# A change to a kernel

A Trainium2 kernel in Tile. Each change is traced through the code before it is run; then its result is given, and at the end why.

## The inputs

From the reference program:

~~~python
kernel_name = 'mk_xattn_seq_d4_seqx_r8_14e508'
~~~

The reference program's inputs, by name, type and shape:

~~~text
x: float32 [32, 64, 256]
ctx_2048: float32 [32, 64, 256]
mask_BxS2_bf1: bool [32, 64]
mask_BxS2_ik0: int32 [32, 64]
mask_1x1xSxS2_fc1: float32 [1, 1, 64, 64]
mask_Bx1xSxS2_ff1: float32 [32, 1, 64, 64]
L0_xattn_gamma: float32 [64]
L0_xattn_beta: float32 [64]
L0_xattn_Wq: float32 [512, 64]
L0_xattn_bq: float32 [512]
L0_xattn_Wkv: float32 [1024, 64]
L0_xattn_bkv: float32 [1024]
L0_xattn_Wo: float32 [64, 512]
L0_xattn_bo: float32 [64]
L1_xattn_Wq: float32 [256, 256]
L1_xattn_Wk: float32 [256, 256]
L1_xattn_Wv: float32 [256, 256]
L1_xattn_Wo: float32 [256, 256]
L1_xattn_ln_gamma: float32 [256]
L1_xattn_ln_beta: float32 [256]
L1_xattn_gate: float32 [1]
L2_xattn_q_w: float32 [256, 256]
L2_xattn_q_b: float32 [256]
L2_xattn_kv_w: float32 [256, 512]
L2_xattn_kv_b: float32 [512]
L2_xattn_out_w: float32 [256, 256]
L2_xattn_out_b: float32 [256]
L2_xattn_postnorm_w: float32 [256]
L2_xattn_mlp_w1: float32 [256, 1024]
L2_xattn_mlp_b1: float32 [1024]
L2_xattn_mlp_w2: float32 [1024, 256]
L2_xattn_mlp_b2: float32 [256]
L3_xattn_ln1_s: float32 [256]
L3_xattn_ln1_b: float32 [256]
L3_xattn_w_qkv: float32 [256, 768]
L3_xattn_b_qkv: float32 [768]
L3_xattn_w_ao: float32 [256, 256]
L3_xattn_b_ao: float32 [256]
L3_xattn_ln2_s: float32 [256]
L3_xattn_ln2_b: float32 [256]
L3_xattn_w_q: float32 [256, 256]
L3_xattn_b_q: float32 [256]
L3_xattn_w_kv: float32 [256, 512]
L3_xattn_b_kv: float32 [512]
L3_xattn_w_co: float32 [256, 256]
L3_xattn_b_co: float32 [256]
L3_xattn_ln3_s: float32 [256]
L3_xattn_ln3_b: float32 [256]
L3_xattn_w1: float32 [256, 1024]
L3_xattn_b1: float32 [1024]
L3_xattn_w2: float32 [1024, 256]
L3_xattn_b2: float32 [256]
~~~

## The kernel

This version passes the check below. Parts that the changes do not touch are left out, as marked.

~~~python
import random
from contextlib import ExitStack, nullcontext
import concourse.bass as bass
import concourse.tile as tile
from concourse import mybir
from concourse.masks import make_identity
from concourse._compat import with_exitstack
F32 = mybir.dt.float32
F32R = mybir.dt.float32r
BF16 = mybir.dt.bfloat16
I32 = mybir.dt.int32
U8 = mybir.dt.uint8
# ... lines 13 to 15 left out
PSUM = bass.MemoryType.PSUM
P = 128
D = 256
NB = 32
S = 64
# ... lines 21 to 25 left out
BIG = 1.0e30
def f32(ap):
    return ap.bitcast(F32) if ap.dtype == F32R else ap
class View:
# ... lines 30 to 35 left out
    def rearrange(self, *p, **k):
        return self._step("rearrange", p, k)
# ... lines 38 to 47 left out
    def shape(self):
        return self.ap.shape
# ... lines 50 to 54 left out
class Root:
    def __init__(self, slot, tiles, ap, psum):
        self.slot, self.tag, self.tiles, self.bufs, self.psum = slot, slot[1], tiles, len(tiles), psum
        self.at = None
        self.view = View(self, (), ap)
        self.make = None
    def real(self):
        if self.make:
            self.tiles[0], self.at, self.make = self.make(), 0, None
        return self.tiles[self.at]
class Op:
    pass
class Plan:
    RING = {"pj": 40}
    SEED, TIE = 4, 0.5
    def __init__(self, engines):
        self.engines = engines
        self.ops, self.on, self.due, self.extra = [], False, 0.0, []
        self.scratch = None
        self.n = 0
        self.tiles, self.early, self.turns, self.named = {}, {}, {}, {}
        self.chain = None
    def lazy(self, make, shape, dt, psum=False):
        r = Root(("lazy", "lazy"), [None], self.shape(shape, dt), psum)
        r.make = make
        return r.view
    def shape(self, shape, dt):
        if self.scratch is None:
# ... lines 83 to 85 left out
        return self.scratch.dram_tensor(f"s{self.n}", tuple(shape), dt, kind="ExternalInput").ap()
    def write(self, o):
        real = lambda x: x.real() if isinstance(x, View) else x
        getattr(self.engines[o.key], o.method)(*[real(x) for x in o.p], **{k: real(x) for k, x in o.k.items()})
    def tile(self, pool, key, shape, dt, tag, name, bufs, psum=False):
        if psum and not self.on:
            return pool.tile(shape, dt, tag=tag, name=name, bufs=bufs)
        slot = (key, tag)
        tiles = self.tiles.get(slot)
        if tiles is None:
            tiles = self.tiles[slot] = [pool.tile(shape, dt, tag=f"{tag}_{i}", name=f"{tag}_{i}", bufs=1) for i in range(bufs)]
            self.early[slot] = []
        assert tuple(tiles[0].shape) == tuple(shape) and tiles[0].dtype == dt, (slot, shape)
        if not self.on:
            r = Root(slot, tiles, None, psum)
            r.at = self.turns[slot] = (self.turns.get(slot, -1) + 1) % bufs
            self.early[slot] = [x for x in self.early[slot] if x.at != r.at] + [r]
            self.named[tiles[r.at].tensor.name if hasattr(tiles[r.at], "tensor") else tiles[r.at].name] = r
            return r.real()
        return Root(slot, tiles, self.shape(shape, dt), psum).view
    def give(self, key, tag, tiles):
        self.tiles[key, tag], self.early[key, tag] = tiles, []
    def engine(self, key):
        plan = self
        class Engine:
            def __getattr__(self, method):
                f = getattr(plan.engines[key], method)
                def call(*p, **k):
                    if not plan.on and plan.chain is None:
                        return f(*p, **k)
                    o = Op()
                    o.key, o.method, o.p, o.k, o.due, o.extra = key, method, p, k, plan.due, plan.extra
                    plan.extra = []
                    (plan.ops if plan.on else plan.chain).append(o)
# ... lines 120 to 124 left out
    def place(self, x):
        ap = x.ap if isinstance(x, View) else x
        root = x.root if isinstance(x, View) else self.named.get(ap.tensor.name)
        steps = [tuple(s) for s in ap.ap]
        f = 1
        for c in tuple(ap.tensor.shape)[1:]:
# ... lines 131 to 135 left out
    def ends(self, o):
        k = dict(o.k)
        p = list(o.p)
        outs = [p[0]] if p and self.is_ap(p[0]) else []
        rest = p[1:]
        for name, x in k.items():
            if name in ("out", "accum_out"):
                outs.append(x)
            elif self.is_ap(x):
                rest.append(x)
        return outs, [x for x in rest if self.is_ap(x)]
    def cost(self, o):
        outs, ins = o.outs, o.ins
        width = lambda x: max(1, self.size(x))
        w = width(outs[0])
        if o.key == "T":
            if o.method == "transpose":
                return 0.11, 0.25, (1, 1)
            l, r = ins[0], ins[1]
            k_, m_ = l.shape[0], self.size(l)
            rows = 4 if k_ <= 32 else 2 if k_ <= 64 else 1
            cols = 4 if m_ <= 32 else 2 if m_ <= 64 else 1
            n_ = self.size(r)
            if l.dtype == F32:
                return max(n_ * 1.67e-3, 0.1 if rows * cols == 1 else 0) / (rows * cols), 0.3, (rows, cols)
            return max(n_ * 0.418e-3, 0.12 if rows * cols == 1 else 0) / (rows * cols), 0.25, (rows, cols)
        if o.key == "S":
            return 0.64, 2.0, None
        w = max([w] + [width(x) for x in ins])
        out_of_banks = any(isinstance(x, View) and x.root.psum for x in ins)
# ... lines 166 to 173 left out
        if o.key == "A":
            gelu = any(x == AF.Gelu_apprx_tanh for x in o.p)
            exp = any(x == AF.Exp or x == AF.Square for x in o.p)
            t = 0.115 + w * 0.92e-3 + 0.105 * len([x for n, x in o.k.items() if n in ("bias", "scale") and self.is_ap(x)])
# ... lines 178 to 182 left out
        three = len([x for x in ins if width(x) > 1]) > 1
        return 0.1 + w * (2.45e-3 if three and not self.repeats(ins[1]) else 1.95e-3), 0.05, None
    @staticmethod
    def repeats(x):
        ap = x.ap if isinstance(x, View) else x
        return any(s == 0 for s, _ in list(ap.ap)[-1:])
    @staticmethod
    def size(x):
        n = 1
        for c in x.shape[1:]:
# ... lines 193 to 195 left out
        self.on = False
# ... lines 197 to 201 left out
    def link(self):
        atoms, seen = [], {}
        for i, o in enumerate(self.ops):
            o.outs, o.ins = self.ends(o)
# ... lines 206 to 208 left out
            if o.key == "T" and last and last.key == "T" and last.root is root and last.form == form and root is not None:
                at = last
                at.ops.append(o)
                at.time += t
                at.late = late
            else:
# ... lines 215 to 217 left out
                atoms.append(at)
            places = [(self.place(x), True) for x in o.outs] + [(self.place(x), False) for x in o.ins]
            places += [((n, None, 0, 1, 0, 1), True) for n in o.extra]
            for (name, rt, p0, p1, f0, f1), writes in places:
                if rt is not None and rt not in at.roots:
                    at.roots.append(rt)
                acc = seen.setdefault(name, [])
                for b, q0, q1, g0, g1, w in acc:
                    if b is at:
                        continue
                    bank = rt is not None and rt.psum and b.key != at.key
                    if bank or ((writes or w) and p0 < q1 and q0 < p1 and f0 < g1 and g0 < f1):
                        at.before[b] = True
                        b.after[at] = True
                if writes:
                    acc[:] = [x for x in acc if not (p0 <= x[1] and x[2] <= p1 and f0 <= x[3] and x[4] <= f1 and x[0] is not at and not (rt is not None and rt.psum))]
                acc.append((at, p0, p1, f0, f1, writes))
        return atoms
    def order(self, atoms):
        ties = random.Random(self.SEED)
        first, left, queue, turn = {}, {}, {}, {}
        for at in atoms:
            at.takes, at.written = [], False
            for r in at.roots:
                r.__dict__.setdefault("users", []).append(at)
                if r not in first and r.at is None:
                    first[r] = at
                left[r] = left.get(r, 0) + 1
        for r, at in first.items():
            src = [b for b in at.before if b.root is not None and b.root.psum and b.key == "T" and not r.psum] if at.key != "T" else []
            owner = src[-1] if src else at
            r.owner = owner
            owner.takes.append(r)
        for at in atoms:
            for r in at.takes:
                queue.setdefault(r.slot, []).append(r)
        for at in atoms:
            at.takes += [r for r in at.roots if r.at is None and r not in at.takes]
        live = {slot: list(rs) for slot, rs in self.early.items()}
# ... lines 257 to 260 left out
        for at in atoms:
# ... lines 262 to 267 left out
        def slots(at):
# ... lines 269 to 275 left out
            for r in at.takes:
                need.setdefault(r.slot, []).append(r)
            for s, rs in need.items():
                q = queue[s]
                if any(r not in q[:self.RING.get(s[1], 1) + len(rs) - 1] for r in rs):
                    return None
                have = live.setdefault(s, [])
                over = len(have) + len(rs) - rs[0].bufs
# ... lines 284 to 290 left out
        while len(out) < n:
            best = None
            for e, rs in ready.items():
                cand = []
                for at in rs:
                    s = slots(at)
                    if s is None:
                        continue
                    t = max(free[e], at.at, s)
                    if at.form is not None and e == "A" and form.get(e) not in (None, at.form):
                        t += 0.4
                    cand.append((t, at))
                if not cand:
                    continue
                t0 = min(t for t, _ in cand)
                t, at = min(((t, at) for t, at in cand if t <= t0), key=lambda x: (x[1].urgent, x[1].index))
                if best is None or t < best[0]:
                    best = (t, at)
            if best is None:
                stuck = [(k, at.due, at.ops[0].method, [r.slot for r in at.takes]) for k, rs in ready.items() for at in rs]
# ... lines 311 to 315 left out
            if at.form is not None:
                if form.get(e) not in (None, at.form):
                    d += 0.12 if e == "T" else 0.0
                    if e == "A":
                        t += 0.9
                form[e] = at.form
            for r in at.takes:
                have = live[r.slot]
                if len(have) >= r.bufs:
# ... lines 325 to 327 left out
                else:
                    r.at = min(set(range(r.bufs)) - {x.at for x in have})
                have.append(r)
# ... lines 331 to 340 left out
            for b in at.after:
                b.wait -= 1
                b.at = max(b.at, (t + d if b.key == e else end) + 0.06 * (b.key != e))
                if not b.wait:
                    ready[b.key].append(b)
            at.written = True
            out.append(at)
# ... lines 348 to 350 left out
def mk_kernel(ctx: ExitStack, tc: tile.TileContext, a: dict, out: bass.AP):
    nc = tc.nc
    plan = Plan(dict(V=nc.vector, A=nc.scalar, G=nc.gpsimd, T=nc.tensor, S=nc.sync))
    V, A, G, T, SY = [plan.engine(k) for k in "VAGTS"]
# ... lines 355 to 361 left out
    pool = lambda name, bufs=1, **k: ctx.enter_context(tc.tile_pool(name=name, bufs=bufs, **k))
# ... lines 363 to 367 left out
    pcur = {}
    cnt = [0]
    def nm(s):
        cnt[0] += 1
        return f"{s}_{cnt[0]}"
    def ct(shape, dt, tag):
        return const.tile(shape, dt, tag=tag, name=tag)
    def wt(shape, dt, tag, bufs=2):
        if cur["boot"]:
            if tag == "kfm":
                return boot[:, 1024:1536].rearrange("p (k t) -> p k t", t=P)
            if cur["second"] == 2 and tag in ahead:
                return plan.tile(cur["w"], "w", shape, dt, tag, nm(tag), 2)
            o = {"xTh": 0, "xTl": 512, "qfm": 1536 - 512 * cur["second"], "craw": 2048, "z": 2048}.get(tag)
            if o is None:
                return plan.lazy(lambda: small.tile(shape, dt, tag=tag + "b", name=nm(tag), bufs=1), shape, dt)
            v = (bootx if dt == F32R else boot)[:, o:o + 512]
            return v.rearrange("p (k t) -> p k t", k=2)
        return plan.tile(cur["w"], "w", shape, dt, tag, nm(tag), bufs)
    cur = {"w": small, "boot": False, "second": 0}
    scnt = [0]
    def lt(shape, dt, tag, bufs=2):
        return cur["l0"].tile(shape, dt, tag=tag, name=nm(tag), bufs=bufs)
    def ps(tag, bufs):
        if plan.chain is not None:
            return plan.lazy(lambda: pcur["p"].tile([P, 512], F32, tag=tag, name=nm(tag), bufs=bufs), [P, 512], F32, True)
        return plan.tile(pcur["p"], "p", [P, 512], F32, tag, nm(tag), bufs, True)
    def pj():
        if pcur["pj"] == 0:
            return ps("pt", 3)
        return ps("pj", 4)
    def mm(o, l, r, start, stop):
        T.matmul(o, l, r, start=start, stop=stop)
    psl0 = tc.tile_pool(name="psl0", bufs=2, space=PSUM)
    pcur["p"] = psl0.__enter__()
    pcur["pj"] = 0
    ident = ct([P, P], F32, "ident")
    make_identity(nc, ident)
    ones = ct([P, P], F32, "ones")
    G.memset(ones, 1.0)
    avg = ct([P, P], F32, "avg")
    G.memset(avg, 1.0 / P)
    nhalf = ct([P, 16], F32, "nhalf")
    G.memset(nhalf, -0.5)
    vbds = [ct([P, GB, 8, 32], F32, f"vbd{i}") for i in range(4)]
    boot = ct([P, 2560], F32, "boot")
    ahead = {t: [ct([P, 2, D], F32R, f"{t}a{i}") for i in range(2)] for t in ("xTh", "xTl")}
    wraws = [t.rearrange("p (k n) -> p k n", k=2) for t in (boot[:, 1024:1536], boot[:, 1536:2048])]
    cur["raws"], cur["rawn"] = 2, 0
    vec_cols = a["vec_cols"]
    vecs = ct([P, a["vecs"].shape[1]], F32, "vecs")
    def vec(name):
        c, n = vec_cols[name]
        return vecs[:, c:c + n]
    def split(hi, lo, src):
        V.tensor_copy(hi, src)
        V.tensor_tensor(lo, src, f32(hi), ALU.subtract)
    def load_unit(w, key, slot, ap, rows=None, mul=None, biases=(), then=None):
        cur["rawn"] += 1
        if cur["raws"] == 2 or cur["rawn"] % 2:
            raw = plan.tile(wraw, "r", [P, 2, D], F32, "wraw", nm("wraw"), 2)
        else:
            raw = wraws[cur["rawn"] // 2 % (cur["raws"] - 2)]
        SY.dma_start(raw, ap.rearrange("(k p) n -> p k n", p=P))
# ... lines 432 to 434 left out
        t = plan.tile(wpool if slot < NW else cur["w"], "ww", [P, 2, 2, D], F32R, f"w{slot}", nm("w"), 1)
        if rows is not None:
            for k in range(2):
                G.tensor_scalar(raw[:, k], raw[:, k], rows[:, k:k + 1], None, ALU.mult)
        elif mul is not None:
            G.tensor_scalar(raw, raw, mul, None, ALU.mult)
        A.copy(t[:, 0], raw)
        (V if slot < 4 and plan.on else G).tensor_tensor(t[:, 1], raw, f32(t[:, 0]), ALU.subtract)
# ... lines 443 to 446 left out
    def bias_f(dst, bvec, base=None):
        def fn(raw):
            for oc in range(2):
                p_ = pj()
                for k in range(2):
                    mm(p_[:, 0:1], raw[:, k, oc * P:(oc + 1) * P], bvec[:, k:k + 1], k == 0, k == 1)
                if base is not None:
# ... lines 454 to 457 left out
    def load_row(base):
        rr = plan.tile(small, "s", [1, D], F32, "rr", nm("rr"), 1)
        SY.dma_start(rr, base.rearrange("(o n) -> o n", o=1))
        return rr
    def bias_row(dst, bvec, base=None):
        def fn(raw):
            p_ = pj()
            for k in range(2):
                bb = plan.tile(small, "s", [P, P], F32, "bb", nm("bb"), 2)
                V.tensor_copy(bb, bvec[:, k:k + 1].broadcast_to([P, P]))
                mm(p_[:, 0:D], bb, raw[:, k, :], k == 0, k == 1 and base is None)
            if base is not None:
# ... lines 470 to 472 left out
    def spread_row(dst, base):
        p_ = pj()
# ... lines 475 to 478 left out
    def l0_load(pr):
# ... lines 480 to 482 left out
        for t, src in ((xd, x4), (cd, c4)):
            for hf in range(2):
                SY.dma_start(t[hf * 64:hf * 64 + 64], src[pr].rearrange("n c s -> c n s"))
            if pr == 0 and t is xd:
                SY.dma_start(vecs, a["vecs"])
        if pr == 0:
            SY.dma_start(wv0, a["L0_Wv"])
            SY.dma_start(bv0, a["L0_bv8"])
        SY.dma_start(xt, x4[pr].rearrange("n c s -> (n c) s"))
        return xd, cd, xt
    l0c = tc.tile_pool(name="l0c", bufs=1)
    l0cpool = l0c.__enter__()
    c0 = lambda shape, dt, tag: l0cpool.tile(shape, dt, tag=tag, name=tag)
    l0p = tc.tile_pool(name="l0", bufs=2)
    cur["l0"] = l0p.__enter__()
# ... lines 498 to 503 left out
    GT = c0([P, 2, P], F32, "GT")
    MT = c0([P, 512], F32, "MT")
    bT = c0([P, 4], F32, "bT")
    cst0 = ct([P, 1], F32, "cst0")
# ... lines 508 to 513 left out
    def fold_g():
        p_ = pj()
# ... lines 516 to 519 left out
        A.activation(GT.rearrange("p j m -> p (j m)"), p_[:, 0:256], AF.Copy, scale=0.125)
    def bias0():
        p_ = pj()
# ... lines 523 to 526 left out
        A.activation(bT, p_[:, 0:4], AF.Copy, scale=0.125)
    def fold_m():
        p_ = pj()
# ... lines 530 to 532 left out
        A.copy(MT, p_)
    crow = c0([1, P], F32, "crow")
    def const0():
        p_ = pj()
# ... lines 537 to 540 left out
    def const1():
        p_ = pj()
        mm(p_[:, 0:1], crow, ones[0:1, 0:1], True, True)
        V.tensor_tensor(cst0, p_[:, 0:1], vec("L0_bo"), ALU.add)
    row1 = ct([P, D], F32, "row1")
    row2 = ct([P, D], F32, "row2")
    row2m = ct([P, D], F32, "row2m")
    row3a = ct([P, D], F32, "row3a")
    row3c, row3m = row1, row2
    bk1 = ct([P, 2], F32, "bk1")
    bv1 = ct([P, 2], F32, "bv1")
    bq2 = ct([P, 2], F32, "bq2")
    bq3 = ct([P, 2], F32, "bq3")
    bk3 = ct([P, 2], F32, "bk3")
    bv3 = ct([P, 2], F32, "bv3")
    bq3c = ct([P, 2], F32, "bq3c")
    b13 = ct([P, 8], F32, "b13")
    gate = ct([P, 2], F32, "gate")
    gt = ct([P, 1], F32, "gt")
    g1 = vec("L1_ln_gamma")
    def weights1(w):
        return [load_unit(w, "k", 0, a["L1_WkT"], rows=g1, biases=[bias_f(bk1, vec("L1_ln_beta"))]),
                load_unit(w, "v", 1, a["L1_WvT"], rows=g1, biases=[bias_f(bv1, vec("L1_ln_beta"))]),
                load_unit(w, "q", 2, a["L1_WqT"], mul=0.25),
                load_unit(w, "o", 3, a["L1_WoT"], rows=gate, biases=[bias_row(row1, bv1)],
                          then=lambda: V.tensor_scalar(row1, row1, gt, None, ALU.mult))]
    def weights2(w):
        return [load_unit(w, "k", 4, a["L2_wk"]), load_unit(w, "v", 5, a["L2_wv"]),
                load_unit(w, "q", 6, a["L2_q_w"], mul=1.0 / 16, then=lambda: G.tensor_scalar(bq2, vec("L2_q_b"), 1.0 / 16, None, ALU.mult)),
# ... lines 570 to 575 left out
    s1q, s2q = ct([P, 2], F32, "s1q"), ct([P, 2], F32, "s2q")
    def quarter(dst, src):
        G.tensor_scalar(dst, src, 0.25, None, ALU.mult)
        return dst
    def weights3s(w):
        return [load_unit(w, "k", 0, a["L3_wk"], rows=s1, biases=[bias_f(bk3, sb1, vec("L3_bk"))]),
                load_unit(w, "v", 1, a["L3_wv"], rows=s1, biases=[bias_f(bv3, sb1, vec("L3_bv"))]),
                load_unit(w, "q", 4, a["L3_wq"], rows=quarter(s1q, s1), biases=[bias_f(bq3, sb1, vec("L3_bq"))],
                          then=lambda: V.tensor_scalar(bq3, bq3, 0.25, None, ALU.mult)),
                load_unit(w, "o", 6, a["L3_w_ao"], biases=[bias_row(row3a, bv3, a["L3_b_ao"])])]
    def weights3c(w):
        return [load_unit(w, "k", 5, a["L3_wkc"]), load_unit(w, "v", 7, a["L3_wvc"]),
                load_unit(w, "q", 8, a["L3_w_q"], rows=quarter(s2q, vec("L3_ln2_s")), biases=[bias_f(bq3c, vec("L3_ln2_b"), vec("L3_b_q"))],
                          then=lambda: V.tensor_scalar(bq3c, bq3c, 0.25, None, ALU.mult)),
# ... lines 590 to 595 left out
    mrows = ct([P, 16, 64], BF16, "mrow")
    m3 = ct([P, 64], F32, "m3")
    c3 = ct([P, 64], F32, "c3")
    kbs = [ct([P, 2, 2, 2, 2, 64], F32, f"kb{i}") for i in range(4)]
    us = [c0([P, 2, 512], F32, f"us{i}") for i in range(4)]
    ind = ct([P, 2, P], BF16, "ind")
    indf = boot[0:4, 0:2 * P].rearrange("t (a p) -> t a p", a=2)
    def masks():
        G.memset(indf, 1.0)
        for t in range(2):
            G.affine_select(indf[:, t], indf[:, t], [[1, P]], ALU.is_ge, 0.0, base=128 * t, channel_multiplier=-64)
            G.affine_select(indf[:, t], indf[:, t], [[-1, P]], ALU.is_ge, 0.0, base=63 - 128 * t, channel_multiplier=64)
        V.tensor_copy(ind[0:4], indf)
        m1r = boot[0:2, 2048:2304].bitcast(U8).rearrange("t (p k) -> t p k", k=64)
        SY.dma_start(m1r, a["mask1"].rearrange("(p t) k -> t p k", t=2))
        m2r = boot[0:4, 1024:2048].bitcast(I32).rearrange("t (p k) -> t p k", k=64)
        for t in range(2):
            SY.dma_start(m2r[2 * t:2 * t + 2], a["mask2"].rearrange("(p t) k -> t p k", t=2))
        for h in range(2):
            V.tensor_scalar(mrows[0:4, h * 8:h * 8 + 8], m2r[:, h * 8:h * 8 + 8], 0.0, -BIG, ALU.is_equal, ALU.mult)
            V.tensor_scalar(mrows[0:2, h * 8:h * 8 + 8], m1r[:, h * 8:h * 8 + 8], 0.0, -BIG, ALU.is_equal, ALU.mult)
        for r in range(1, 4):
            SY.dma_start(ind[32 * r:32 * r + 4], ind[0:4])
            SY.dma_start(mrows[32 * r:32 * r + 4], mrows[0:4])
        for i in range(2):
            SY.dma_start(m3[i * 64:(i + 1) * 64], a["mask3"])
        V.tensor_scalar(c3, m3, -1.0, 10000.0, ALU.add, ALU.mult)
        A.activation(gt, vec("L1_gate"), AF.Tanh)
        V.tensor_copy(gate, gt.broadcast_to([P, 2]))
    def rsqrt(dst, var, n, eps):
        t = plan.tile(small, "s", [P, n], F32, "rsq", nm("rsq"), 3)
        G.tensor_scalar(t, var, eps, None, ALU.add)
        G.tensor_tensor(dst, t, nhalf[:, 0:n], ALU.pow)
    def pair():
        return pcur["p"].tile([P, 2, 512], F32, tag="sc", name=nm("sc"), bufs=2)
    def l0_stats(pr, loaded=None):
# ... lines 632 to 639 left out
        E.tensor_tensor(sq, mv[:, :, 0], mv[:, :, 0], ALU.mult)
        E.tensor_tensor(mv[:, :, 1], mv[:, :, 1], sq, ALU.add)
        return dict(xd=xd, cd=cd, xt=xt, mv=mv, T=[None] * 4, U=[us[(pr * 2 + n) % 4] for n in range(2)])
    def l0_norm(pr, s):
        xd = s["xd"]
        p_ = pj()
# ... lines 646 to 648 left out
        def scale():
            e, E = ("G", G) if pr else ("V", V)
            var = lt([P, 2], F32, "var0")
            E.tensor_tensor(var, ms[:, :, 0], ms[:, :, 0], ALU.mult)
# ... lines 653 to 657 left out
            E.tensor_scalar(sA, rstd, gam0, None, ALU.mult)
            sB = lt([P, 2], F32, "sB0")
            E.tensor_tensor(sB, ms[:, :, 0], sA, ALU.mult)
            E.tensor_scalar(sB, sB, -1.0, bet0, ALU.mult, ALU.add)
            for n in range(2):
                E.tensor_scalar(xd[:, n], xd[:, n], sA[:, n:n + 1], sB[:, n:n + 1], ALU.mult, ALU.add)
        return scale
    def two():
        return ps("pt", 3), ps("pt", 3)
    def l0_queries(s, j):
        p_ = two()
        for r in range(2):
            mm(p_[r], GT[r * 64:r * 64 + 64, j], s["xd"][r * 64:r * 64 + 64].rearrange("p n s -> p (n s)"), True, True)
        s["post"] = []
        for r in range(2):
            hp = 2 * j + r
            t = s["T"][hp] = lt([P, 2, D], F32, "T", 6)
            t = t.rearrange("p n s -> p (n s)")
            if r == 0:
                s["post"].append(lambda t=t, hp=hp: A.activation(t, p_[0], AF.Identity, bias=bT[:, hp:hp + 1]))
            else:
                s["post"].append(lambda t=t, hp=hp: V.tensor_scalar(t, p_[1], bT[:, hp:hp + 1], None, ALU.add))
    def l0_values(s, n):
        p_ = two()
        for kh in range(2):
            r = slice(kh * 64, kh * 64 + 64)
            mm(p_[kh], s["cd"][r, n, kh * P:kh * P + P], MT[r], True, True)
        s["post"] = [lambda: A.copy(s["U"][n][:, 0], p_[0]), lambda: V.tensor_copy(s["U"][n][:, 1], p_[1])]
    def l0_evict(s, i):
        s["post"][i]()
    def l0_scores(s, hp, n):
        p_ = pair()
        for qh in range(2):
            for r in range(2):
                rr = slice(r * 64, r * 64 + 64)
                mm(p_[:, r, qh * D:(qh + 1) * D], s["T"][hp][rr, n, qh * P:(qh + 1) * P], s["cd"][rr, n], True, True)
        return dict(p=p_, e=[], sm=[])
# ... lines 695 to 697 left out
    def l0_exp(u, r):
        sm = lt([P, 2], F32, "sm0", 8)
        e = lt([P, 2, D], F32, "E0", 8)
        for qh in range(2):
            i = r * 2 + qh
            A.activation(e[:, qh], u["p"][:, r, qh * D:(qh + 1) * D], AF.Exp, bias=u["mx"][:, i:i + 1], accum_out=sm[:, qh:qh + 1])
        u["e"].append(e)
        u["sm"].append(sm)
    def l0_scale(u, r):
# ... lines 707 to 709 left out
        G.tensor_tensor(e, e, rs.unsqueeze(2).broadcast_to([P, 2, D]), ALU.mult)
    def l0_turn(u, r):
        pt = ps("pt", 3)
        for kh in range(2):
            for qh in range(2):
                T.transpose(pt[:, kh * D + qh * P: kh * D + qh * P + P], u["e"][r][:, qh, kh * P:(kh + 1) * P], ident)
        pe = lt([P, 512], F32, "PT0", 6)
        u.setdefault("pt", []).append(pe)
        if r == 0:
            return lambda: V.tensor_copy(pe, pt)
        return lambda: A.copy(pe, pt)
# ... lines 721 to 780 left out
    def put(d, s_, bias):
        if bias is None:
            A.copy(d, s_)
        else:
            A.activation(d, s_, AF.Identity, bias=bias)
    def k_out(w, x, bias):
        o = wt([P, 4, P], F32, "kfm", 2).rearrange("p (i c) t -> p i c t", i=2)
        p_ = pj()
# ... lines 789 to 793 left out
    def v_out(w, x, vb, vl, part=None):
        p_ = pj()
        for i in range(2):
            proj_t(w, x, i, p_[:, i * D:(i + 1) * D])
        for b in range(2):
            for e in range(2):
                src = p_[b * 64:(b + 1) * 64].rearrange("p (i h e d) -> p i h e d", i=2, e=2, d=16)[:, :, :, e]
                if part is None:
# ... lines 802 to 805 left out
                if vl == 1 and b == 0 and e == 0 or cur["boot"] and e == 0:
                    V.tensor_copy(dst, src)
                else:
                    A.copy(dst, src)
    def kbd_make(kt, kbs_, part=None):
        for e in range(2):
            src = kt.rearrange("(p e) i c t -> e p i (c t)", e=2)[e]
            if part is None:
                SY.dma_start(kbs_[0].rearrange("(p e) h i c b k -> e p h (i c b k)", e=2)[e, :, e], src.rearrange("p i t -> p (i t)"))
            else:
                for i in range(2):
                    SY.dma_start(kbs_[i].rearrange("(p e) h i c b k -> e p h i (c b k)", e=2)[e, :, e, part], src[:, i])
    def a_scores(u):
        st, i, kb = u["st"], u["i"], u["kb"]
        pr = u["g"] * 2 + i
        s4_ = plan.tile(pcur["p"], "p", [P, 4, 512], F32, "s4", nm("s4"), 1, True)[:, :, 0:256]
        for c in range(2):
# ... lines 823 to 825 left out
            tiles = [(r, b) for r in range(4) for b in range(2)]
            for fill in ((True, False) if mrow is not None else (False,)):
                for r, b in tiles:
                    o = cols[b * 64:(b + 1) * 64, r, c]
                    rr = slice(32 * r, 32 * r + 32)
                    if fill:
                        mm(o, ind[32 * r:32 * r + 4, mrow, b * 64:(b + 1) * 64], mrows[32 * r:32 * r + 4, pr].unsqueeze(1).broadcast_to([4, 2, 64]), True, False)
                    else:
                        mm(o, st["q"][rr, oc, (i * 2 + b) * 64:(i * 2 + b + 1) * 64], kb[rr, :, part if u["two"] else i, oc, b], mrow is None, True)
# ... lines 835 to 837 left out
        u["e"] = wt([P, 4, 256], F32, "E", NE)
        u["ev"] = u["e"].rearrange("p r (h k) -> p r h k", k=u["nk"])
        u["mx"] = wt([P, 16], F32, "mx", 4)[:, 0:ng]
        u["sm"] = wt([P, 16], F32, "sm", 4)[:, 0:ng]
    heads = lambda t: t.rearrange("p (r h) -> p r h", r=4)
    def a_mask_load(u):
        if u["kind"] == "x":
            mk = u["mk"] = wt([P, 64], F32, "mk", 3)
            SY.dma_start(mk, a["mask4"][(u["g"] * 2 + u["i"]) * P:(u["g"] * 2 + u["i"] + 1) * P])
            u["ck"] = wt([P, 64], F32, "ck", 3)
    def a_mask(u):
        if u["kind"] == "x":
            G.tensor_scalar(u["ck"], u["mk"], -1.0, 10000.0, ALU.add, ALU.mult)
# ... lines 851 to 853 left out
        V.tensor_tensor(u["ev"], u["src"], spread(u["mk"]), ALU.mult)
# ... lines 855 to 862 left out
    def a_exp(u):
        A.activation(u["e"], u["e"], AF.Exp)
# ... lines 865 to 867 left out
    def a_scale(u):
# ... lines 869 to 871 left out
        for x in range(2):
            sl = u["ev"][:, :, x * n2:(x + 1) * n2]
            G.tensor_tensor(sl, sl, heads(u["sm"])[:, :, x * n2:(x + 1) * n2].unsqueeze(3).broadcast_to([P, 4, n2, u["nk"]]), ALU.mult)
    def a_rows(u):
        u["rx"] = []
        if u["kind"] != "k":
            rx = wt([P, 16, 16], F32, "rx", 2)
            sm = u["sm"].rearrange("p (r c h) -> p r c h", r=4, c=2).unsqueeze(4).broadcast_to([P, 4, 2, 2, 16])
# ... lines 880 to 892 stand in the diff
        for c, rx in enumerate(u["rx"]):
            T.transpose(o_[:, D + c * P:D + (c + 1) * P], rx, ident)
        for oc in ((u["s"],) if u["two"] else (0, 1)):
            pts = u["pt"] if u["two"] else [u["pt"][oc]]
            for b in range(2):
                for j in range(len(pts)):
                    for hp in range(4):
                        mm(o_[hp * 32:(hp + 1) * 32, oc * P + b * 64: oc * P + b * 64 + 64],
                           st["v"][j][:, i * 2 + b, oc * 4 + hp], pts[j][:, hp, b * 64:(b + 1) * 64], j == 0, j == len(pts) - 1)
    def a_fin(u):
# ... lines 903 to 906 left out
        c = slice(u["s"], u["s"] + 1) if u["two"] else slice(0, 2)
        hv, lv = [t[:, c, i * P:(i + 1) * P] for t in st["o"]]
        ov = o_[:, 0:D].rearrange("p (c t) -> p c t", c=2)[:, c]
        if u["kind"] == "k":
            A.copy(hv, ov)
            V.tensor_tensor(lv, ov, f32(hv), ALU.subtract)
        else:
            rb = wt([P, 2, P], F32, "rb", 2)
            A.copy(rb.rearrange("p c t -> p (c t)"), o_[:, D:2 * D])
            V.tensor_tensor(rb, ov, rb, ALU.mult)
            A.copy(hv, rb)
            G.tensor_tensor(lv, rb, f32(hv), ALU.subtract)
    def out_add(w, x, resid, dst):
        p_ = pj()
# ... lines 921 to 927 left out
    otok = out.rearrange("n c s -> (n c) s").rearrange("(g i p) s -> g p i s", i=2, p=P)
    xs = [ct([P, 2, D], F32, f"x{g}") for g in range(NG)]
    w1, w2, w3s, w3c, w3m = {}, {}, {}, {}, {}
    chains = []
    def chain(*fns):
        plan.chain = c = []
        for fn in fns:
            fn()
        plan.chain = None
        chains.append(c)
        return c
    used, rest = {}, {}
    def fill(keys, most, k):
        for c in chains:
            was = None
            while c and rest.get(id(c), -1) < k:
                o = c[0]
                if o.key == "S":
                    rest[id(c)] = k + 1 if len(c) > 1 and c[1].key != "S" else -1
                else:
                    if o.key not in keys:
                        break
                    o.outs, o.ins = plan.ends(o)
                    t = plan.cost(o)[0]
                    drains = o.key in "VA" and any(isinstance(x, View) and x.root.psum for x in o.ins)
                    if o.key == "T" and was == "T":
                        drains = True
                    if not drains and (used.get(o.key, 0) or not most[o.key]) and used.get(o.key, 0) + t > most[o.key]:
                        break
                    used[o.key] = used.get(o.key, 0) + t
                    was = o.key
                c.pop(0)
                plan.write(o)
        chains[:] = [c for c in chains if c]
    sets, first_of, last_of = [], {}, {}
    kinds = "kksx"
    grp = {}
    for l in range(4):
        for g in range(NG):
            st = grp[l, g] = {"mrow": [0] if l == 0 else [1, None] if l == 1 else [None]}
            first_of[l, g] = len(sets)
            for i in range(2):
                for s_ in range(2 if l == 1 else 1):
                    sets.append(dict(l=l, g=g, i=i, s=s_, two=l == 1, kind=kinds[l], st=st, last=s_ == (l == 1), end=i == 1 and s_ == (l == 1)))
# ... lines 972 to 987 left out
    def step(name, due, fn, *need):
        steps.append(dict(name=name, due=due, fn=fn, need=need))
    def norm_steps(l, g, key, load, due, src=()):
        st = grp.setdefault((l, g), {})
        n = f"{key}{l}{g}"
        def fetch():
            st["raw"] = wt([P, 2, D], F32, "craw", 1)
            SY.dma_start(st["raw"], ctok[g])
# ... lines 996 to 1008 left out
    def turn_steps(l, g, key, due, src=()):
        st = grp.setdefault((l, g), {})
# ... lines 1011 to 1013 left out
    def ctx_steps(l, g, due, src=()):
        st = grp[l, g]
        n = f"c{l}{g}"
        def fetch():
            st["raw"] = wt([P, 2, D], F32, "craw", 1)
            SY.dma_start(st["raw"], a["ctxT"][:, g * D:(g + 1) * D].rearrange("(k p) t -> p k t", p=P))
        def split_():
            hi, lo = fm_tiles()
            A.copy(hi, st["raw"])
# ... lines 1023 to 1026 left out
    def key_step(l, g, key, w, bias, due, part=None):
        st = grp[l, g]
        n = f"k{l}{g}" + ("" if part is None else str(part))
# ... lines 1030 to 1033 left out
    def value_step(l, g, key, w, due, part=None, clear=False):
        st = grp[l, g]
        def fn():
# ... lines 1037 to 1040 left out
            v_out(w["v"], st[key], st["v"] if part is not None else st["v"][0], l, part)
        step(f"v{l}{g}" + ("" if part is None else str(part)), due, fn, f"{key}{l}{g}")
    def query_step(l, g, key, w, bias, row, due):
# ... lines 1044 to 1046 left out
        if row is not None:
# ... lines 1048 to 1053 left out
    def mlp_steps(l, g, w, b1, row, key, dues, out_=None):
# ... lines 1055 to 1069 left out
        def down(j):
            if j == 0:
                plan.extra.append("acc")
                st["acc"] = pj()
# ... lines 1074 to 1076 left out
            if j == 3:
                plan.extra.append("acc")
                V.tensor_tensor(xs[g].rearrange("p i d -> p (i d)"), acc, xs[g].rearrange("p i d -> p (i d)"), ALU.add)
                if out_ is not None:
                    SY.dma_start(out_, xs[g])
# ... lines 1082 to 1087 left out
    for l in range(4):
        for g in range(NG):
# ... lines 1090 to 1097 left out
            elif l == 1:
# ... lines 1099 to 1106 left out
                def post_a(g=g, st=st):
                    st["ao"] = wt([P, 2, D], F32, "z", 2)
                    out_add(w2["o"], st["o"], xs[g], st["ao"])
                    add_row(st["ao"], row2)
                def post_b(g=g, st=st):
                    ss = wt([P, 2], F32, "ss", 2)
                    sqd = wt([P, 2, P], F32, "rb", 2).rearrange("p c t -> p (c t)")
                    for i in range(2):
                        A.activation(sqd, st["ao"][:, i], AF.Square, accum_out=ss[:, i:i + 1])
                    G.tensor_scalar(ss, ss, 1.0 / D, None, ALU.mult)
                    st["rr"] = wt([P, 2], F32, "rrms", 2)
                    rsqrt(st["rr"], ss, 2, 1e-6)
                def post_c(g=g, st=st):
                    for i in range(2):
                        V.tensor_scalar(st["ao"][:, i], st["ao"][:, i], st["rr"][:, i:i + 1], None, ALU.mult)
# ... lines 1122 to 1144 left out
    def run(x):
# ... lines 1146 to 1150 left out
        plan.due = x["due"]
        x["fn"]()
    def attend(n):
# ... lines 1154 to 1156 left out
        plan.due = n + 0.5
        for gen in loads.get(n, ()):
            next(gen)
        u = sets[n]
        for nme in (f"q{u['l']}{u['g']}", f"v{u['l']}{u['g']}" + ("1" if u["two"] else "")):
            run(by_name[nme])
        plan.due = n
        a_mask_load(u)
        a_scores(u)
        if u["kind"] != "k":
            a_mask(u)
        a_max(u)
        a_sub(u)
        a_exp(u)
# ... lines 1171 to 1178 stand in the diff
        cur["boot"] = True
        for t, tiles in ahead.items():
            plan.give("w", t, tiles)
        for g in range(3):
            cur["second"] = g
            for nme in ("a0{}a", "a0{}b", "a0{}c", "a0{}", "k0{}", "v0{}", "x0{}", "q0{}") if g < 2 else ("a0{}a", "a0{}b", "a0{}c", "a0{}", "x0{}"):
                x = next(x for x in steps if x["name"] == nme.format(g))
                x["need"] = ()
                run(x)
        cur["boot"] = False
    fixed[0] = True
    for t in kbs:
        G.memset(t, 0.0)
    sts = [l0_stats(0, first)]
    norm0 = l0_norm(0, sts[0])
    bias0()
    fold_g()
# ... lines 1196 to 1200 left out
    sts.append(l0_stats(1))
# ... lines 1202 to 1207 left out
    lim = dict(G=1.4, T=1.6, A=0.8, V=0.8)
    for k in range(NP + 2):
# ... lines 1210 to 1212 left out
        used.clear()
        if k == 2:
# ... lines 1215 to 1219 left out
            both = [[], []]
            for i, gen in enumerate(units):
                plan.chain = []
                next(gen)
                next(gen)
                both[i % 2] += plan.chain
                if i == 3:
                    w1_left = [len(both[0]), len(both[1])]
                plan.chain = None
            chains.extend(both)
            w1_left = [len(b) - n for b, n in zip(both, w1_left)]
            boots = None
        if k > 2 and boots is None and all(len(b) <= n for b, n in zip(both, w1_left)):
            boots = chain(boot_steps)
            chains.insert(0, chains.pop())
        if live:
            pairs[k] = [l0_scores(sts[pr], hp, 0)]
            if k == 0:
                l0_norm(1, sts[1])()
            pairs[k].append(l0_scores(sts[pr], hp, 1))
            if k == 0:
                for n in range(2):
                    l0_max(pairs[k][n])
# ... lines 1243 to 1252 left out
            l0_scale(pairs[k - 1][1], 1)
        if k == 2:
            const0()
        if k == 3:
            const1()
        if norm and hp == 3:
            norm()
            norm = None
            used["G"] = 2.0
        if k >= 3:
            fill("GT", lim, k)
        if live:
            if k:
                for u in pairs[k]:
                    l0_max(u)
            for r in range(2):
                l0_exp(pairs[k][0], r)
            if part:
                for i in range(2):
                    l0_evict(part, i)
            l0_scale(pairs[k][0], 0)
            l0_scale(pairs[k][0], 1)
        if k >= 3:
            fill("AV", dict(lim, V=0.0), k)
        if k >= 2:
            i = k - 2
            for e in range(2):
                l0_out(sts[i // 4], i % 4, e, pairs[i], xs[i // 8][:, i // 4 % 2])
            del pairs[i]
        if live:
            l0_exp(pairs[k][1], 0)
        if k >= 1 and k - 1 in pairs:
            l0_turn(pairs[k - 1][0], 0)()
            l0_turn(pairs[k - 1][0], 1)()
        if live:
            l0_scale(pairs[k][1], 0)
            l0_exp(pairs[k][1], 1)
        if k >= 1 and k - 1 in pairs:
            l0_turn(pairs[k - 1][1], 0)()
            l0_turn(pairs[k - 1][1], 1)()
        if live:
            if hp == 1 and pr + 2 < 2 * NG:
                sts.append(l0_stats(pr + 2))
            if hp == 2 and pr + 2 < 2 * NG:
                norm = l0_norm(pr + 2, sts[pr + 2])
        if k >= 3:
            fill("AV", lim, k)
    while chains:
        used.clear()
        k += 1
        fill("GTAV", lim, k)
    l0p.__exit__(None, None, None)
    l0c.__exit__(None, None, None)
    cur["w"] = pool("work", 2)
    for t, tiles in ahead.items():
        tiles += [cur["w"].tile([P, 2, D], F32R, tag=f"{t}_{i}", name=f"{t}_{i}", bufs=1) for i in range(2)]
    psl0.__exit__(None, None, None)
    pcur["p"] = pool("psum", 2, space=PSUM)
    pcur["pj"] = 1
    loads = {}
    def load_at(n, gens, every=1):
        for i, gen in enumerate(gens):
            for j in range(2):
                loads.setdefault(n + i * every + j, []).append(gen)
    g3, g4, g5 = weights3s(w3s), weights3c(w3c), weights3m(w3m)
    load_at(7, later[4:6])
    load_at(16, later[6:7])
# ... lines 1320 to 1324 left out
    steps.sort(key=lambda x: x["due"])
    by_name.update((x["name"], x) for x in steps)
    for tag, os_ in (("craw", (2048,)), ("z", (0, 512))):
        plan.give("w", tag, [boot[:, o:o + 512].rearrange("p (k t) -> p k t", k=2) for o in os_])
    plan.on = True
    fixed[1] = nc.sync.engine
    for n in range(NS):
        if n == 4:
            cur["raws"] = 4
# ... lines 1334 to 1336 left out
    plan.go()
    nc.pop_inst_callback()
def kernel(**inputs):
# ... lines 1340 to 1342 left out
    I = {k: np.asarray(v) for k, v in inputs.items()}
# ... lines 1344 to 1346 left out
    arr = {
        "x": C(I["x"]), "ctx": C(I["ctx_2048"]), "ctxT": C(I["ctx_2048"].reshape(NB * S, D).T),
# ... lines 1349 to 1353 left out
        "L0_Wo": heads(I["L0_xattn_Wo"].T),
        "L0_bq8": C(I["L0_xattn_bq"].reshape(8, 64).T), "L0_bv8": C(I["L0_xattn_bkv"][512:].reshape(8, 64).T),
        "L1_WqT": C(I["L1_xattn_Wq"].T[:, pm]), "L1_WkT": C(I["L1_xattn_Wk"].T[:, pm]),
        "L1_WvT": C(I["L1_xattn_Wv"].T), "L1_WoT": C(I["L1_xattn_Wo"].T),
# ... lines 1358 to 1367 left out
    def addv(name, v):
        nonlocal c
        v = v.reshape(-1, 128).T
        cols.append(v)
        vec_cols[name] = (c, v.shape[1])
        c += v.shape[1]
# ... lines 1374 to 1384 left out
    for i, n in enumerate(("L3_bq", "L3_bk", "L3_bv")):
        v = I["L3_xattn_b_qkv"][i * 256:(i + 1) * 256]
        addv(n, v[pm] if i < 2 else v)
    for i, n in enumerate(("L3_bkc", "L3_bvc")):
# ... lines 1389 to 1392 left out
    aps = {k: nc.dram_tensor(f"in_{k}", v.shape, mybir.dt.from_np(v.dtype), kind="ExternalInput").ap() for k, v in arr.items()}
    aps["vec_cols"] = vec_cols
    out = nc.dram_tensor("out_0", (NB, S, D), F32, kind="ExternalOutput").ap()
    with tile.TileContext(nc, schedule_with_timeline_sim=True) as tc:
        mk_kernel(tc, aps, out)
    r = run_bass_kernel_spmd(nc, [{f"in_{k}": v for k, v in arr.items()}], core_ids=[0])
    return r.results[0]["out_0"]
~~~

## The check

Each version is built for the chip and then run in the instruction-level simulator with its race detector on. The run must end, and the outputs must be finite and agree with the reference within bounds. A version can fail by a data race, a semaphore race, a deadlock, NaN or inf, wrong values, a read of memory that it has not written, or a refusal by the build. The simulator fills memory that was never written with NaN and refuses most reads of bytes that still belong to an earlier tile. Tile gives a tile its slot at its first write; tiles of one tag take their slots in the order in which the code first writes them, while other ready work may be reordered; a deadlock over slots is found when the kernel is built. The race detector takes semaphore waits and drains, with what follows from them, as order. Queue order serves between TensorE's matmuls and transposes, except in the row-tile case below; on another engine it does not order a compute instruction's write after an earlier compute instruction's read, whatever the distance. It also counts as data races, when nothing orders them, two engines on one PSUM bank and 32-partition quadrant, reads included; two matmuls from different row tiles of one tiling mode into one bank and quadrant; and two Pool instructions in which different Q7 cores both read or both write the same 16 partitions, the cores being counted from each operand's start partition. A wait on an engine's compute instruction covers its earlier compute instructions. Most reads of SBUF or PSUM bytes last written under another tensor's name are refused, padding included.

## Change 1, to the kernel above

~~~diff
--- before.py
+++ after.py
@@ -880,13 +880,18 @@
             A.copy(rx.rearrange("p (c r h) d -> p r c h d", c=2, r=4), sm)
             rx = rx.rearrange("p (c h) d -> p c (h d)", c=2)
             u["rx"] = [rx[:, 0], rx[:, 1]]
-    def a_turn(u, c):
-        pt = pj()
+    def a_turn(u):
+        pts = [pj(), pj()]
         for r in range(4):
-            T.transpose(pt[:, r * P:(r + 1) * P], u["e"][:, r, c * P:(c + 1) * P], ident)
-        pe = wt([P, 4, P], F32, "PTe", 4)
-        A.copy(pe.rearrange("p h q -> p (h q)"), pt)
-        u.setdefault("pt", []).append(pe)
+            for h in range(2):
+                for c in range(2):
+                    q = slice((h ^ c) * 64, (h ^ c) * 64 + 64)
+                    T.transpose(pts[c][:, r * P + q.start:r * P + q.stop], u["e"][q, r, c * P:(c + 1) * P], ident[q, q])
+        u["pt"] = []
+        for pt in pts:
+            pe = wt([P, 4, P], F32, "PTe", 4)
+            A.copy(pe.rearrange("p h q -> p (h q)"), pt)
+            u["pt"].append(pe)
     def a_values(u):
         st, i = u["st"], u["i"]
         o_ = u["at"] = pj()
@@ -1171,8 +1176,7 @@
         a_sum(u)
         a_scale(u)
         a_rows(u)
-        a_turn(u, 0)
-        a_turn(u, 1)
+        a_turn(u)
         a_values(u)
         a_fin(u)
     def boot_steps():
~~~

### Trace

1. The diff, hunk by hunk.
 - Hunk 1 replaces `a_turn(u, c)` with `a_turn(u)`. It takes two `pj()` tiles at once (PSUM, tag `pj`, `[P, 512]` F32, one bank each, 4 slots). The four `[128,128]` transposes per bank become sixteen `[64,128]` transposes over the two banks, reading `u["e"][q, r, c * P:(c + 1) * P]` and `ident[q, q]`. Two `PTe` tiles are then filled by `A.copy` and listed in `u["pt"]`.
 - Hunk 2 replaces two calls by one `a_turn(u)` in `attend`.

2. Are the operands legal and the values right? `u["e"]` is `[P, 4, 256]` F32, so the input is 64 partitions by 128 columns, from partition 0 or 64. `ident[0:64, 0:64]` and `ident[64:128, 64:128]` are both 64×64 identities on the same partitions as the input. The result is 128 partitions by 64 columns, all F32. With r=0, c=0, h=0 it lands in columns 0:64; with h=1 in 64:128. With r=3, c=1, h=0, q is 64:128 and the result lands in columns 448:512. Each bank gets 4×2×64 = 512 columns, all written once. `pts[c][k, r*128+q]` becomes `e[q, r, c*128+k]`, as before. The values agree.

3. Do the readers still get what they expect? `a_values` uses `pts = u["pt"] if u["two"] else [u["pt"][oc]]`, so the list order c=0, c=1 matters; the loop `for pt in pts` appends in that order. Each `A.copy` reads a full bank whose 512 columns are written by step 2. `PTe` keeps shape and tag, and nothing is left unwritten.

4. Could holding two `pj` tiles from the start run the four slots into a deadlock? All transposes into either bank need only `u["e"]` and `ident`. Filling and evicting the first bank does not depend on the second being obtained. The old code also took two tiles before `o_`, in the same sequence. The slot bookkeeping of the planner is partly left out (lines 269 to 275 and 284 to 290), but no new circular need appears in the printed code.

5. Does a transpose into a bank destroy earlier results there? A `first_mm` clears bits and not data, and nothing accumulates in these banks. Columns already written survive.

6. Which array rows does each transpose use? The input has K=64 starting at partition 0 or 64, and the row position follows where the operands start in SBUF, per the Trainium skill's page "TensorE: Matmul & The Clock Gate". So q=0:64 is row tile 0 and q=64:128 is row tile 64, in one tiling mode. The old full-height transposes used all 128 rows and had only one row tile.
 With A = `pts[0]` and B = `pts[1]`, the first trip, r=0, is:
 - #1 h=0,c=0: rows 0, bank A, columns 0:64
 - #2 h=0,c=1: rows 64, bank B, columns 64:128
 - #3 h=1,c=0: rows 64, bank A, columns 64:128
 - #4 h=1,c=1: rows 0, bank B, columns 0:64
 r=1 repeats this at columns 128:256, and r=3 at 384:512. Each output spans all 128 partitions, hence all four quadrants.

7. Do #1 and #3 collide? Both write bank A in every quadrant, from different row tiles. The page "PSUM — Partial Sum Buffer" of the Trainium skill says that different row tiles cannot access one bank at the same time and that software must synchronise them; disjoint columns do not help. The XOR in `(h ^ c) * 64` makes neighbours #1 and #2 hit different banks, so the code evidently tries to separate them. The question is whether anything orders #1 before #3.

8. Candidate orders, tested. #2 precedes #3 on row tile 64, so queue order holds between those two, and #1 and #2 write different banks; but #1 and #3 are on different row tiles of one bank, where the check gives no queue order. A chain through #2 holds no wait or drain, so it likely does not order #1 before #3. No semaphore wait stands between them: every one of the sixteen is a TensorE instruction whose inputs, `u["e"]` and `ident`, are ready before the first. Tile gives a same-bank pair of TensorE instructions queue order only, and row tiles are precisely the case where that is insufficient. Evictions come after the bank is full, so they place no wait inside it. Measured matmuls start and end in program order, yet the check does not take that as order across row tiles in one bank.

9. Does the planner add an order, or even keep this sequence? In `link`, transposes merge only when `last.root is root`. A and B alternate, and at the r boundary #4 is B while the next is A, so the atoms stay single. An edge needs `bank`, which requires `b.key != at.key`, or overlapping columns. #1 and #3 have key "T" on both sides and columns 0:64 against 64:128, so no edge arises. `order` may thus even place #1 and #3 next to each other, since the XOR pattern is protected by nothing. An edge in the plan would only be queue order in any case.

10. Does the rest of the kernel confirm the hazard? `l0_scores` writes row tile r to `p_[:, r, ...]`, a bank of its own, and `a_scores` writes row tile r to `cols[..., r, c]` in a four-bank tile. Those places give each row tile its own bank; the new `a_turn` gives two row tiles one bank.

11. Weighing. Values, operands, coverage and slots close. What remains is two row tiles writing the same bank and quadrants without a wait, in every attention unit of every layer run by `attend`, on every schedule. The forecast is a data race on the `pj` bank between TensorE transposes, with numbers that would otherwise be expected to agree.

Verdict before the run: it fails with a data race (chance of passing: 6 in 100).

### Result

The version failed with a data race.

~~~text
PsumBankConflict: PSUM bank conflict (core 0): PE WRITE(pj_3_6575) and the earlier PE WRITE(pj_3_6575) both use PSUM bank 7, partitions 0-31, and nothing orders them: the earlier instruction is PE instruction #2555 and engine PE is only synchronized with PE instructions through #2530. PSUM collision: two Tensor Engine matmuls from different row tiles (stationary operands at SBUF partitions 64 and 0, tiling mode 64x128) write the same PSUM bank quadrant (partitions 0-127 and 0-127) without ordering. The PE array runs different row tiles of one tiling mode concurrently; on trn2 this is NRT error 1004 (PSUM_COLLISION) at 4 or more fp32 columns per matmul and silently wrong sums at 1-2 columns.
Prior Instruction I-6852 :  PE Matmult wait:S[Pool_49]>=497 out=[dt.float32@pj_3_6575_set+64:[[512, 128], [1, 64]]] in=[dt.float32@ident_72_set+8256:[[128, 64], [1, 64]], dt.float32@E_0_6561_set+65536:[[1024, 64], [1, 128]]] start_tensor_calc=True stop_tensor_calc=True is_transpose=True tile_size=(64, 128) tile_position=(64, 0) 
Current Instruction I-6853 :  PE Matmult out=[dt.float32@pj_3_6575_set:[[512, 128], [1, 64]]] in=[dt.float32@ident_72_set:[[128, 64], [1, 64]], dt.float32@E_0_6561_set:[[1024, 64], [1, 128]]] start_tensor_calc=True stop_tensor_calc=True is_transpose=True tile_size=(64, 128) tile_position=(0, 0) 
~~~

## Trying a fix

Steps 6 to 9 found this: I-6852, position (64, 0), columns from +64, and I-6853, position (0, 0), columns from 0, share `pj_3_6575` in bank 7, unordered. The repair indexes banks by row half and makes `a_values` follow; waits would serialise the tiles.

~~~diff
--- before.py
+++ after.py
@@ -884,13 +884,14 @@
         pts = [pj(), pj()]
         for r in range(4):
-            for h in range(2):
-                for c in range(2):
-                    q = slice((h ^ c) * 64, (h ^ c) * 64 + 64)
-                    T.transpose(pts[c][:, r * P + q.start:r * P + q.stop], u["e"][q, r, c * P:(c + 1) * P], ident[q, q])
+            for c in range(2):
+                for h in range(2):
+                    q = slice(h * 64, h * 64 + 64)
+                    o = c * D + r * 64
+                    T.transpose(pts[h][:, o:o + 64], u["e"][q, r, c * P:(c + 1) * P], ident[q, q])
         u["pt"] = []
         for pt in pts:
             pe = wt([P, 4, P], F32, "PTe", 4)
             A.copy(pe.rearrange("p h q -> p (h q)"), pt)
-            u["pt"].append(pe)
+            u["pt"].append(pe.rearrange("p h q -> p (h q)").rearrange("p (c r q) -> p c r q", c=2, r=4))
     def a_values(u):
         st, i = u["st"], u["i"]
@@ -899,10 +900,10 @@
             T.transpose(o_[:, D + c * P:D + (c + 1) * P], rx, ident)
         for oc in ((u["s"],) if u["two"] else (0, 1)):
-            pts = u["pt"] if u["two"] else [u["pt"][oc]]
+            cs = (0, 1) if u["two"] else (oc,)
             for b in range(2):
-                for j in range(len(pts)):
+                for j, c in enumerate(cs):
                     for hp in range(4):
                         mm(o_[hp * 32:(hp + 1) * 32, oc * P + b * 64: oc * P + b * 64 + 64],
-                           st["v"][j][:, i * 2 + b, oc * 4 + hp], pts[j][:, hp, b * 64:(b + 1) * 64], j == 0, j == len(pts) - 1)
+                           st["v"][j][:, i * 2 + b, oc * 4 + hp], u["pt"][b][:, c, hp], j == 0, j == len(cs) - 1)
     def a_fin(u):
         st, i = u["st"], u["i"]
~~~

Row tile 0 now writes only `pts[0]` and row tile 64 only `pts[1]`, whatever order the planner picks. Each bank still receives 2×4×64 = 512 columns and one full `A.copy`; `a_values` needs query half `b`, which is exactly tile `b`, at column half `c` of `u["e"]` and head row `hp`. Slot counts stay the same. The remaining risk is planner slot pressure from longer use of both `PTe` tiles, or a left-out reader of `u["pt"]`; both look small. Chance of passing: 87 in 100.

The patched version passed the check.

The run confirms that one row tile per `pj` bank clears the conflict and that the reindexed `a_values` keeps the outputs within bounds; it was not run on a chip. The patch cures the fault without an added wait and keeps all sixteen half-height transposes. It gives up one independence: where `u["two"]` is false, the `oc` 0 matmuls with `b` 1 now need the second `A.copy`. No left-out reader of `u["pt"]` came to light.

## Why change 1 failed

By the Trainium skill's PSUM page, different row tiles must not write one bank at the same time, whatever their columns, and software has to order them. Before the change, each full-height transpose used all 128 array rows, so one row tile fed each bank and queue order was enough. A chip would likely be harmed (not run): the PSUM page gives error 1004 at 4 or more fp32 columns per matmul, and these transposes write 64.

The trace in hindsight. The cause was reached; the deciding steps 6, 7 and 9 hold in what they say of row tiles, the shared bank and the missing planner edge.

Step 8 overreaches in saying that the inputs of all sixteen "are ready before the first": the printed loop of `a_scale` issues two Pool instructions (`for x in range(2)`), likely one per column half, so the second half may be ready only after a transpose of the first has been issued. A Pool wait would still not order one PE write behind the other. Step 11's "on every schedule" is not shown by one run. Step 7 misreads the XOR: `pts[c]` alone puts neighbours #1 and #2 in different banks, and `(h ^ c) * 64` only gives them different row tiles. The hazard between #1 and #3 is the same either way.

The result settles step 9's doubt: #3 was emitted directly before #1. Step 9's single atoms lean on left-out lines of `link`, step 4's slots on `slots(at)`, and step 10's `a_scores` bank on an unprinted definition of `cols`. The patched version met no slot deadlock with its alternating banks, in line with step 4.

To carry over. When full-height TensorE transposes or matmuls are cut to 64 or 32 partitions, list for each PSUM bank the start partitions of the operands feeding it. Give each row tile of one tiling mode its own bank, or outputs in other 32-partition quadrants of the bank, or order the writes by a semaphore wait or an explicit drain: disjoint columns, alternating source order and queue order do not separate row tiles of one tiling mode.
